# A change to a kernel

A Trainium2 kernel in raw Bass. Each change is traced through the code before it is run; then its result is given, and at the end why.

## The inputs

From the reference program:

~~~python
kernel_name = 'mk_conv_seq_d4_conv_nhwc384_r4_5c7c70'
~~~

The reference program's inputs, by name, type and shape:

~~~text
x: float32 [8, 16, 16, 96]
L0_conv_w1: float32 [16, 9, 8, 12, 12, 2]
L0_conv_b1: float32 [16, 9, 8, 12, 2]
L0_conv_norm1_w: float32 [96]
L0_conv_norm1_b: float32 [96]
L0_conv_norm2_w: float32 [96]
L0_conv_norm2_b: float32 [96]
L0_conv_mlp_w1: float32 [96, 384]
L0_conv_mlp_b1: float32 [384]
L0_conv_mlp_w2: float32 [384, 96]
L0_conv_mlp_b2: float32 [96]
L1_conv_Wu: float32 [96, 192]
L1_conv_bu: float32 [192]
L1_conv_Wv: float32 [96, 192]
L1_conv_bv: float32 [192]
L1_conv_Wo: float32 [192, 96]
L1_conv_bo: float32 [96]
L1_conv_r1_pw: float32 [1, 128]
L1_conv_r1_pb: float32 [128]
L1_conv_r1_lw: float32 [3, 128, 128]
L1_conv_r1_lb: float32 [3, 128]
L1_conv_r1_ow: float32 [128, 192]
L1_conv_r1_ob: float32 [192]
L1_conv_r2_pw: float32 [1, 128]
L1_conv_r2_pb: float32 [128]
L1_conv_r2_lw: float32 [3, 128, 128]
L1_conv_r2_lb: float32 [3, 128]
L1_conv_r2_ow: float32 [128, 192]
L1_conv_r2_ob: float32 [192]
L2_conv_ln_g: float32 [96]
L2_conv_ln_b: float32 [96]
L2_conv_w_in: float32 [384, 96]
L2_conv_w_out: float32 [96, 192]
L2_conv_f_wih_fw: float32 [288, 192]
L2_conv_f_whh_fw: float32 [288, 96]
L2_conv_f_bih_fw: float32 [288]
L2_conv_f_bhh_fw: float32 [288]
L2_conv_f_wih_rv: float32 [288, 192]
L2_conv_f_whh_rv: float32 [288, 96]
L2_conv_f_bih_rv: float32 [288]
L2_conv_f_bhh_rv: float32 [288]
L2_conv_b_wih_fw: float32 [288, 192]
L2_conv_b_whh_fw: float32 [288, 96]
L2_conv_b_bih_fw: float32 [288]
L2_conv_b_bhh_fw: float32 [288]
L2_conv_b_wih_rv: float32 [288, 192]
L2_conv_b_whh_rv: float32 [288, 96]
L2_conv_b_bih_rv: float32 [288]
L2_conv_b_bhh_rv: float32 [288]
L3_conv_ln_g: float32 [96]
L3_conv_ln_b: float32 [96]
L3_conv_w_in: float32 [384, 96]
L3_conv_w_out: float32 [96, 192]
L3_conv_f_wih_fw: float32 [288, 192]
L3_conv_f_whh_fw: float32 [288, 96]
L3_conv_f_bih_fw: float32 [288]
L3_conv_f_bhh_fw: float32 [288]
L3_conv_f_wih_rv: float32 [288, 192]
L3_conv_f_whh_rv: float32 [288, 96]
L3_conv_f_bih_rv: float32 [288]
L3_conv_f_bhh_rv: float32 [288]
L3_conv_b_wih_fw: float32 [288, 192]
L3_conv_b_whh_fw: float32 [288, 96]
L3_conv_b_bih_fw: float32 [288]
L3_conv_b_bhh_fw: float32 [288]
L3_conv_b_wih_rv: float32 [288, 192]
L3_conv_b_whh_rv: float32 [288, 96]
L3_conv_b_bih_rv: float32 [288]
L3_conv_b_bhh_rv: float32 [288]
~~~

## The kernel

This version passes the check below. Parts that the changes do not touch are left out, as marked.

~~~python
from contextlib import ExitStack
import numpy as np
import concourse.bass as bass
from concourse import mybir
F32 = mybir.dt.float32
F16 = mybir.dt.float16
ALU = mybir.AluOpType
ACT = mybir.ActivationFunctionType
P = 128
BATCH, SIDE, C = 8, 16, 96
SEQ = SIDE * SIDE
TOKENS = BATCH * SEQ
TILES = TOKENS // P
HALVES = SEQ // P
BANK = 512
# ... lines 16 to 20 left out
FQ = FREQS // QUARTERS
COMPLEX = 2 * BLOCK
HIDDEN = 4 * C
CHUNKS = 2
D1 = CHUNKS * C
LAGS = 2 * SIDE - 1
RPE = 128
DEPTH = 3
GRUS = ("f_%s_fw", "b_%s_rv", "f_%s_rv", "b_%s_fw")
GATES = 3
STEPS = 16
CHUNK_COUNT = SEQ // STEPS
RING = 2 * STEPS
GROUPS = 2
AFTER_0 = 0.6
PER = 2 * BATCH
def flat(ap):
    return ap.rearrange("p a b -> p (a b)")
# ... lines 39 to 41 left out
    def __init__(self, nc, ctx, name, stream, out, eps, centred=True):
        sb = lambda n, shape: ctx.enter_context(nc.sbuf_tensor(f"{name}_{n}", shape, F32))
        sem = lambda n: ctx.enter_context(nc.semaphore(f"{name}_{n}"))
        self.stream, self.out, self.eps, self.centred = stream, out, eps, centred
        self.stats = sb("stats", [P, TILES, 6])
        self.moments = sb("moments", [P, TILES, 2])
        self.power = sb("power", [P, TILES])
        self.exponent = sb("exponent", [P, TILES])
        self.guess = sb("guess", [P, TILES])
        self.work = sb("work", [P, TILES])
        self.rstd = sb("rstd", [P, TILES])
        self.chained = sem("chained")
        self.power_ready = sem("power_ready")
        self.guess_ready = sem("guess_ready")
        self.rows_ready = sem("rows_ready")
def norm_vector(e, n):
    count = 0
    def link(ins):
        nonlocal count
        count += 1
        ins.then_inc(n.chained, 1)
        e.wait_ge(n.chained, count)
    e.memset(n.exponent[:], -0.5).then_inc(n.power_ready, 1)
    for i in range(TILES):
        last = e.bn_stats(n.stats[:, i, :], n.stream[:, i, :])
    link(last)
    for i in range(TILES):
        last = e.bn_aggr(n.moments[:, i, :], n.stats[:, i, :])
# ... lines 70 to 82 left out
    for i in range(TILES):
# ... lines 84 to 89 left out
        ins.then_inc(n.rows_ready, 1)
def norm_gpsimd(e, n):
    e.wait_ge(n.power_ready, 2)
    e.tensor_tensor(n.guess[:], n.power[:], n.exponent[:], ALU.pow).then_inc(n.guess_ready, 1)
def transposes(e, n, ident, banks, turned):
# ... lines 95 to 101 stand in the diff
        w_raw = sb("w_raw", [C, FREQS * COMPLEX])
        w_for = [sb("w_for_re", [C, FREQS, 32]), sb("w_for_im", [C, FREQS, 32])]
        bias = sb("bias", [P, FQ * BLOCKS])
        dft = sb("dft", [P, HALVES, 2 * FREQS])
# ... lines 106 to 112 stand in the diff
        by_freq = spread[0:FQ].rearrange("p f n b -> p (f n b)")[:, 0:BATCH * BLOCKS * QUARTERS * COMPLEX]\
            .rearrange("p (b n m) -> p b n m", b=BATCH, n=BLOCKS)
        shift0 = sb("shift0", [C, 1])
        loaded = sem("loaded")
        w_loaded = sem("w_loaded")
        chained = sem("chained")
# ... lines 119 to 127 left out
        turned = sem("turned")
        turn_saved_v = sem("turn_saved_v")
        turn_saved_s = sem("turn_saved_s")
        inverted = sem("inverted")
# ... lines 132 to 141 stand in the diff
                e.dma_start(dft[:], d["dft"]).then_inc(loaded, 16)
                e.dma_start(mask[:], d["mask"]).then_inc(loaded, 16)
# ... lines 144 to 157 stand in the diff
                e.tensor_scalar(shift0[:], affine[:, 1:2], float(SIDE), None, ALU.mult).then_inc(chained, 1)
                e.wait_ge(evacuated, BATCH)
                e.wait_ge(chained, 1)
                e.tensor_scalar(spectrum[:, 0, :], spectrum[:, 0, :], shift0[:], None, ALU.add).then_inc(shifted, 1)
                e.wait_ge(shifted, 1)
                for n in range(0, BLOCKS, 2):
                    e.tensor_scalar(spread[:, :, n, :], spectrum[:], mask[:, n:n + 1], None, ALU.mult)\
# ... lines 165 to 170 stand in the diff
                        ins = e.tensor_tensor(
                            mixed[:, :, f].rearrange("p (n b) -> p n b", b=BATCH),
# ... lines 173 to 178 stand in the diff
                    src = banks[m % 8][0:FQ, :].rearrange("p (b j m) -> p b j m", b=4, j=QUARTERS)[:, :, :, 0:COMPLEX]
                    dst = by_freq[:, b0:b0 + 4, n, :].rearrange("p b (j m) -> p b j m", j=QUARTERS)
                    e.tensor_copy(dst, src).then_inc(turn_saved_v, 1)
# ... lines 182 to 219 left out
            def _(e):
                e.wait_ge(loaded, 48)
                for b in range(BATCH):
# ... lines 223 to 227 left out
                    last.then_inc(transformed, 1)
                e.wait_ge(w_ready, 5)
# ... lines 230 to 235 stand in the diff
                            last = e.matmul(banks[k][32 * j:32 * j + 32, f8 * 64:(f8 + 1) * 64],
                                            w_for[part][:, freq, :], flat(spread[:, 2 * freq + part, :, :]),
                                            start=(part == 0), stop=(part == 1), skip_group_check=True)
                    if f8 == 7 or f == FQ - 1:
                        last.then_inc(products, 1)
                for m in range(16):
                    n, b0 = m // 2, 4 * (m % 2)
                    e.wait_ge(relu_done, n + 1)
                    if m >= 8:
                        e.wait_ge(turn_saved_v if m % 2 == 0 else turn_saved_s, (m - 8) // 2 + 1)
                    for b in range(4):
                        last = e.transpose(banks[m % 8][0:FQ, b * P:(b + 1) * P], mixed[:, n * BATCH + b0 + b, :], ident[:])
                    last.then_inc(turned, 1)
                e.wait_ge(turn_saved_v, 8)
                e.wait_ge(turn_saved_s, 8)
                for g in range(4):
                    half, pair = g // 2, g % 2
                    out = banks[g][:, 0:4 * C].rearrange("p (b n o) -> p b n o", b=4, n=BLOCKS)
                    for k in range(2 * QUARTERS):
                        j, part = divmod(k, 2)
# ... lines 256 to 262 stand in the diff
        sem = lambda n: ctx.enter_context(nc.semaphore("mlp_" + n))
        KH = HIDDEN // P
        NB = TOKENS // BANK
# ... lines 266 to 269 left out
        loaded, turned, scaled = sem("loaded"), sem("turned"), sem("scaled")
        up, activated, down, added, base = sem("up"), sem("activated"), sem("down"), sem("added"), sem("base")
        norm = Norm(nc, ctx, "mlpn", spatial, rows, 1e-5)
        with nc.Block() as block:
            @block.sync
            def _(e):
                for dst, name in ((w1, "L0_mlp_w1"), (w2, "L0_mlp_w2"), (b1, "L0_mlp_b1"), (b2, "L0_mlp_b2"), (affine, "L0_norm2")):
                    e.dma_start(dst[:], d[name]).then_inc(loaded, 16)
            @block.gpsimd
            def _(e):
                norm_gpsimd(e, norm)
                e.wait_ge(loaded, 80)
                e.tensor_tensor(residual[:], residual[:], b2[:].unsqueeze(1).to_broadcast([P, TILES, C]), ALU.add)\
                    .then_inc(base, 1)
            @block.vector
            def _(e):
                norm_vector(e, norm)
                e.wait_ge(base, 1)
                for k in range(NB):
                    e.wait_ge(down, k + 1)
                    e.tensor_tensor(stream[:, 4 * k:4 * k + 4, :], residual[:, 4 * k:4 * k + 4, :],
                                    banks[6 + k % 2][:, 0:4 * C].rearrange("p (t c) -> p t c", c=C), ALU.add)\
                        .then_inc(added, 1)
# ... lines 293 to 307 left out
            def _(e):
                transposes(e, norm, ident, banks, turned)
                e.wait_ge(scaled, NB)
                for k in range(NB + 1):
# ... lines 312 to 318 left out
                    if k >= 1:
                        q = k - 1
                        e.wait_ge(activated, KH * k)
                        if q >= 2:
                            e.wait_ge(added, q - 1)
                        for t in range(4):
                            for m in range(KH):
                                last = e.matmul(banks[6 + q % 2][:, t * C:(t + 1) * C],
# ... lines 327 to 425 stand in the diff
    n = SIDE - abs(lag)
    to, of = (slice(lag, SIDE), slice(0, n)) if lag >= 0 else (slice(0, n), slice(-lag, SIDE))
    return to, of
def toeplitz(nc, d, stream, ident, coef, weights):
    with ExitStack() as ctx:
        sb = lambda n, shape, dt=F32: ctx.enter_context(nc.sbuf_tensor("l1_" + n, shape, dt))
        sem = lambda n: ctx.enter_context(nc.semaphore("l1_" + n))
        NB = TOKENS // BANK
        NDIAG = 4
        rows = sb("rows", [P, TILES, C])
# ... lines 436 to 439 left out
        acc = sb("acc", [C, CHUNKS, TOKENS])
        diag = sb("diag", [C, NDIAG, C])
        base = sb("base", [P, TILES, C])
        loaded, turned, copied = sem("loaded"), sem("turned"), sem("copied")
        uv_done, v_ready, u_ready = sem("uv_done"), sem("v_ready"), sem("u_ready")
        diag_ready, diag_used, conv_done = sem("diag_ready"), sem("diag_used"), sem("conv_done")
        acc_step, summed, gated, projected, added, based = (sem("acc_step"), sem("summed"), sem("gated"),
                                                            sem("projected"), sem("added"), sem("based"))
        norm = Norm(nc, ctx, "l1n", stream, rows, 1e-6, centred=False)
        splits = [WeightSplit(nc, ctx, w) for w in weights]
        banks = [ctx.enter_context(nc.psum_tensor(f"l1_bank{i}", [P, BANK], F32)) for i in range(8)]
        def bank_of(uv, m, k):
            return 4 + (4 * (2 * uv + m) + k) % 4
        with nc.Block() as block:
            @block.sync
            def _(e):
                for dst, name in ((w_uv, "L1_w_uv"), (b_uv, "L1_b_uv"), (w_o, "L1_w_o"), (b_o, "L1_b_o")):
                    e.dma_start(dst[:], d[name]).then_inc(loaded, 16)
                for split in splits:
                    split.load(e, d)
# ... lines 460 to 476 left out
            def _(e):
                norm_vector(e, norm)
                steps = 0
                for m in range(CHUNKS):
                    e.wait_ge(v_ready, NB * (m + 1))
                    for i, (axis, lag) in enumerate(DVE_LAGS):
# ... lines 483 to 492 left out
                        e.wait_ge(acc_step, steps)
                        e.scalar_tensor_tensor(out=row(to, acc), in0=row(of, v), scalar=a, in1=row(to, acc),
                                               op0=ALU.mult, op1=ALU.add).then_inc(acc_step, 1)
                        steps += 1
                    e.wait_ge(acc_step, steps)
                    for k in range(NB):
                        cols = slice(k * BANK, (k + 1) * BANK)
                        e.wait_ge(conv_done, m + 1)
                        e.tensor_tensor(acc[:, m, cols], acc[:, m, cols], banks[4 * m + k][0:C, :], ALU.add)\
                            .then_inc(summed, 1)
                    e.wait_ge(summed, NB * (m + 1))
                    e.wait_ge(u_ready, NB * (m + 1))
                    e.tensor_tensor(v[:, m, :], acc[:, m, :], u[:, m, :], ALU.mult).then_inc(gated, 1)
                e.wait_ge(based, 1)
                for k in range(NB):
                    e.wait_ge(projected, k + 1)
                    e.tensor_tensor(stream[:, 4 * k:4 * k + 4, :], base[:, 4 * k:4 * k + 4, :],
                                    banks[k][:, 0:4 * C].rearrange("p (t c) -> p t c", c=C), ALU.add)\
                        .then_inc(added, 1)
            @block.scalar
            def _(e):
                for k in range(NB):
                    e.wait_ge(turned, 4 * k + 4)
# ... lines 516 to 529 left out
            def _(e):
# ... lines 531 to 547 left out
                for m in range(CHUNKS):
                    for i, (axis, lag) in enumerate(PE_LAGS):
                        e.wait_ge(diag_ready, m * len(PE_LAGS) + i + 1)
                        to, of = shifted(v, axis, lag)
                        for k in range(NB):
# ... lines 553 to 558 left out
                            last = e.matmul(row(to, dst), diag[:, (m * len(PE_LAGS) + i) % NDIAG, :], row(of, src),
                                            start=(i == 0), stop=(i == len(PE_LAGS) - 1))
                        last.then_inc(diag_used, 1)
                    e.wait_ge(diag_used, (m + 1) * len(PE_LAGS))
                    e.sem_inc(conv_done, 1)
                e.wait_ge(gated, CHUNKS)
                for k in range(NB):
                    for t in range(4):
                        tile = 4 * k + t
                        for m in range(CHUNKS):
                            last = e.matmul(banks[k][:, t * C:(t + 1) * C], v[:, m, tile * P:(tile + 1) * P], w_o[:, m, :],
                                            start=(m == 0), stop=(m == CHUNKS - 1))
                    last.then_inc(projected, 1)
class GruWeights:
    def __init__(self, nc, ctx, layer):
        n = len(GRUS) * GATES
        self.layer = layer
        self.hidden = ctx.enter_context(nc.sbuf_tensor(f"{layer}_w_hidden", [C + 1, 2, n, P], F16))
        self.input = ctx.enter_context(nc.sbuf_tensor(f"{layer}_w_input", [C + 1, 2, CHUNKS, n, P], F16))
class WeightSplit:
    def __init__(self, nc, ctx, weights):
        n = len(GRUS) * GATES
        layer = weights.layer
        hidden_raw = ctx.enter_context(nc.sbuf_tensor(f"{layer}_w_hidden_raw", [C + 1, n, P], F32))
        input_raw = ctx.enter_context(nc.sbuf_tensor(f"{layer}_w_input_raw", [C + 1, CHUNKS, n, P], F32))
        self.raw = ((hidden_raw, f"{layer}_whh", weights.hidden), (input_raw, f"{layer}_wih", weights.input))
        self.loaded = ctx.enter_context(nc.semaphore(f"{layer}_w_raw_loaded"))
        self.hi_ready = ctx.enter_context(nc.semaphore(f"{layer}_w_hi_ready"))
        self.lo_ready = ctx.enter_context(nc.semaphore(f"{layer}_w_lo_ready"))
    def load(self, e, d):
        for raw, name, _ in self.raw:
            e.dma_start(raw[:], d[name]).then_inc(self.loaded, 16)
    def hi(self, e):
        e.wait_ge(self.loaded, 32)
        for raw, _, parts in self.raw:
            e.activation(parts[:, 0], raw[:], ACT.Copy).then_inc(self.hi_ready, 1)
    def lo(self, e):
        for i, (raw, _, parts) in enumerate(self.raw):
            e.wait_ge(self.hi_ready, i + 1)
            e.tensor_tensor(parts[:, 1], raw[:], parts[:, 0], ALU.subtract).then_inc(self.lo_ready, 1)
def gru_layer(nc, d, layer, stream, ident, weights, out_dram=None):
    with ExitStack() as outer:
        sbo = lambda n, shape, dt=F32: outer.enter_context(nc.sbuf_tensor(f"{layer}_{n}", shape, dt))
        gate = sbo("gate", [C, CHUNKS, TOKENS])
        history = sbo("history", [C, SEQ, GROUPS, PER])
# ... lines 604 to 612 left out
def gru_input(nc, d, layer, stream, ident, forward, backward, gate, w_out, w_loaded):
    with ExitStack() as ctx:
        sb = lambda n, shape, dt=F32: ctx.enter_context(nc.sbuf_tensor(f"{layer}i_{n}", shape, dt))
        sem = lambda n: ctx.enter_context(nc.semaphore(f"{layer}i_{n}"))
        NB = TOKENS // BANK
        TB = BANK // BATCH
        rows = sb("rows", [P, TILES, C])
# ... lines 620 to 622 left out
        loaded, turned, scaled, projected = sem("loaded"), sem("turned"), sem("scaled"), sem("projected")
        hi_ready, lo_ready, gate_ready, filled, reversed_ = (sem("hi_ready"), sem("lo_ready"), sem("gate_ready"),
                                                                    sem("filled"), sem("reversed"))
        norm = Norm(nc, ctx, f"{layer}n", stream, rows, 1e-5)
        banks = [ctx.enter_context(nc.psum_tensor(f"{layer}i_bank{i}", [P, BANK], F32)) for i in range(8)]
# ... lines 628 to 631 left out
            def _(e):
                e.dma_start(w_in[:], d[f"{layer}_w_in"]).then_inc(loaded, 16)
                e.dma_start(affine[:], d[f"{layer}_ln"]).then_inc(loaded, 16)
                e.dma_start(w_out[:], d[f"{layer}_w_out"]).then_inc(w_loaded, 16)
            @block.gpsimd
            def _(e):
                norm_gpsimd(e, norm)
                e.wait_ge(norm.guess_ready, 1)
                for i, x in enumerate((forward, backward)):
                    for part in range(2):
                        e.memset(x[0:C, part, :, SEQ:, :], 0.0).then_inc(filled, 1)
                        e.wait_ge(filled, 4 * i + 2 * part + 1)
                        e.memset(x[C:C + 1, part, 1, :, :], 1.0 - part).then_inc(filled, 1)
                        e.wait_ge(filled, 4 * i + 2 * part + 2)
            @block.vector
            def _(e):
                norm_vector(e, norm)
                for i, (m, k) in enumerate(order[:INNER]):
                    cols = slice(k * TB, (k + 1) * TB)
                    e.wait_ge(hi_ready, i + 1)
                    e.tensor_tensor(forward[0:C, 1, m, cols, :], banks[4 + i % 4][0:C, :].rearrange("p (t b) -> p t b", b=BATCH),
                                    forward[0:C, 0, m, cols, :], ALU.subtract).then_inc(lo_ready, 1)
                e.wait_ge(lo_ready, INNER)
                for part in range(2):
                    for m in range(CHUNKS):
                        e.tensor_copy(backward[0:C, part, m, 0:SEQ, :], forward[0:C, part, m, SEQ - 1::-1, :]).then_inc(reversed_, 1)
# ... lines 658 to 674 left out
            def _(e):
                transposes(e, norm, ident, banks, turned)
                e.wait_ge(loaded, 32)
                e.wait_ge(scaled, NB)
                x_all = flat(xT[:])
                for i, (m, k) in enumerate(order):
                    if i >= 4:
                        done = i - 3
                        e.wait_ge(lo_ready, min(done, INNER))
                        if done > INNER:
                            e.wait_ge(gate_ready, done - INNER)
                    e.matmul(banks[4 + i % 4][0:C, :], w_in[:, m * C:(m + 1) * C], x_all[:, k * BANK:(k + 1) * BANK],
                             start=True, stop=True).then_inc(projected, 1)
def gru_steps(nc, layer, weights, forward, backward, history):
    with ExitStack() as ctx:
        sb = lambda n, shape, dt=F32: ctx.enter_context(nc.sbuf_tensor(f"{layer}s_{n}", shape, dt))
        sem = lambda n: ctx.enter_context(nc.semaphore(f"{layer}s_{n}"))
        pairs = lambda n, shape, dt=F32: [sb(f"{n}{g}", shape, dt) for g in range(GROUPS)]
# ... lines 693 to 714 stand in the diff
                done = 0
                def prepare(ins):
                    nonlocal done
                    done += 1
                    ins.then_inc(prepared, 1)
# ... lines 720 to 766 stand in the diff
                e.wait_ge(prepared, 1)
                e.activation(warm[:], warm[:], ACT.Sigmoid)
                e.wait_ge(prepared, PREPARED)
                with e.Fori(0, TURNS):
                    for q in range(RING):
                        p, s = divmod(q, STEPS)
# ... lines 773 to 786 stand in the diff
                with e.Fori(0, TURNS) as turn:
                    for p in range(2):
                        chunk = turn * 2 + p
# ... lines 790 to 799 stand in the diff
            @block.tensor
            def _(e):
# ... lines 802 to 826 left out
                with e.Fori(0, TURNS) as turn:
                    for q in range(RING):
# ... lines 829 to 833 left out
                        for g in range(GROUPS):
# ... lines 835 to 841 stand in the diff
                            e.wait_ge(hi_ready[g], q + 1)
# ... lines 843 to 846 left out
                            e.wait_ge(lo_ready[g], q + 1)
                            for gate in (2, 0, 1):
# ... lines 849 to 860 stand in the diff
        sem = lambda n: ctx.enter_context(nc.semaphore(f"{layer}o_{n}"))
        NB = TOKENS // BANK
        y = sb("y", [C, CHUNKS, SEQ, BATCH])
        s_tok = sb("s_tok", [C, CHUNKS, BATCH, SEQ])
        summed, silu_done, gated, projected, added, stored = (sem("summed"), sem("silu_done"), sem("gated"),
                                                             sem("projected"), sem("added"), sem("stored"))
        banks = [ctx.enter_context(nc.psum_tensor(f"{layer}o_bank{i}", [P, BANK], F32)) for i in range(NB)]
# ... lines 868 to 887 left out
            def _(e):
                for m in range(CHUNKS):
                    e.wait_ge(summed, m + 1)
                    for h in range(2):
                        part = y[:, m, h * P:(h + 1) * P, :]
                        e.activation(part, part, ACT.Silu).then_inc(silu_done, 1)
            @block.tensor
            def _(e):
                e.wait_ge(w_loaded, 16)
                e.wait_ge(gated, 2 * CHUNKS)
                for k in range(NB):
                    for t in range(4):
                        b, half = divmod(4 * k + t, HALVES)
                        for m in range(CHUNKS):
                            last = e.matmul(banks[k][:, t * C:(t + 1) * C], s_tok[:, m, b, half * P:(half + 1) * P], w_out[:, m, :],
                                            start=(m == 0), stop=(m == CHUNKS - 1))
                    last.then_inc(projected, 1)
            if out_dram is not None:
                @block.sync
                def _(e):
                    for k in range(NB):
                        e.wait_ge(added, k + 1)
                        e.dma_start(out_dram[:, 4 * k:4 * k + 4, :], stream[:, 4 * k:4 * k + 4, :]).then_inc(stored, 16)
                    e.wait_ge(stored, 16 * NB)
def build(nc, d, out):
    with ExitStack() as ctx:
        stream = ctx.enter_context(nc.sbuf_tensor("stream", [P, TILES, C], F32))
        ident = ctx.enter_context(nc.sbuf_tensor("ident", [P, P], F32))
        coef = ctx.enter_context(nc.sbuf_tensor("coef", [C, CHUNKS, 2, LAGS], F32))
        loaded_x = ctx.enter_context(nc.semaphore("loaded_x"))
        with nc.Block() as block:
            @block.sync
# ... lines 920 to 927 stand in the diff
        gru_layer(nc, d, "L3", stream, ident, weights[1], out.rearrange("(t p) c -> p t c", p=P))
# ... lines 929 to 938 left out
    pos = np.arange(1 - SIDE, SIDE).reshape(1, LAGS)
# ... lines 940 to 968 left out
    for layer in ("L2", "L3"):
# ... lines 970 to 995 left out
~~~

## The check

Each version is built for the chip and then run in the instruction-level simulator with its race detector on. The run must end, and the outputs must be finite and agree with the reference within bounds. A version can fail by a data race, a semaphore race, a deadlock, NaN or inf, wrong values, a read of memory that it has not written, or a refusal by the build. The simulator fills memory that was never written with NaN and refuses most reads of bytes that still belong to an earlier tile.

## Change 1, to the kernel above

~~~diff
--- before.py
+++ after.py
@@ -95,7 +95,14 @@
     for i in range(TILES):
         e.wait_ge(n.rows_ready, i + 1)
         e.transpose(banks[i // 4][0:C, (i % 4) * P:(i % 4 + 1) * P], n.out[:, i, :], ident[:]).then_inc(turned, 1)
-def fourier(nc, d, stream, ident, loaded_x, x_bytes):
+def fourier(nc, d, stream, ident, coef, loaded_x, x_bytes):
+    with ExitStack() as ctx:
+        rows, spatial, residual = (ctx.enter_context(nc.sbuf_tensor("l0_" + n, [P, TILES, C], F32))
+                                   for n in ("rows", "spatial", "residual"))
+        banks = [ctx.enter_context(nc.psum_tensor(f"l0_bank{i}", [P, BANK], F32)) for i in range(8)]
+        mix_frequencies(nc, d, stream, ident, coef, loaded_x, x_bytes, rows, spatial, residual, banks)
+        mlp(nc, d, stream, spatial, residual, rows, banks, ident)
+def mix_frequencies(nc, d, stream, ident, coef, loaded_x, x_bytes, rows, spatial, residual, banks):
     with ExitStack() as ctx:
         sb = lambda n, shape, dt=F32: ctx.enter_context(nc.sbuf_tensor("l0_" + n, shape, dt))
         sem = lambda n: ctx.enter_context(nc.semaphore("l0_" + n))
@@ -106,7 +113,6 @@
         idft = sb("idft", [FQ, QUARTERS * 2 * HALVES, P])
         mask = sb("mask", [C, BLOCKS])
         affine = sb("affine", [C, 2])
-        rows = sb("rows", [P, TILES, C])
         spectrum = sb("spectrum", [C, 2 * FREQS, BATCH])
         spread = sb("spread", [C, 2 * FREQS, BLOCKS, BATCH])
         mixed = sb("mixed", [P, BLOCKS * BATCH, FQ])
@@ -132,10 +138,8 @@
         stream_s = sem("stream_s")
         xs_ready = sem("xs_ready")
         norm = Norm(nc, ctx, "l0n", stream, rows, 1e-5)
-        spatial = sb("spatial", [P, TILES, C])
-        residual = sb("residual", [P, TILES, C])
-        banks = [ctx.enter_context(nc.psum_tensor(f"l0_bank{i}", [P, BANK], F32)) for i in range(8)]
         PRODUCT_BANKS = -(-FQ // 8)
+        rpe = Coefficients(nc, ctx, coef, ident, banks[PRODUCT_BANKS:])
         with nc.Block() as block:
             @block.sync
             def _(e):
@@ -144,14 +148,17 @@
                 e.dma_start(affine[:], d["L0_norm1"]).then_inc(loaded, 16)
                 e.dma_start(w_raw[:], d["L0_w1"]).then_inc(w_loaded, 16)
                 e.dma_start(bias[:], d["L0_b1"]).then_inc(w_loaded, 16)
+                rpe.load(e, d)
                 e.dma_start(idft[:], d["idft"]).then_inc(w_loaded, 16)
             @block.gpsimd
             def _(e):
                 for w in w_for:
                     e.memset(w[:, :, COMPLEX:32], 0.0).then_inc(w_ready, 1)
                 norm_gpsimd(e, norm)
+                rpe.guesses(e)
             @block.vector
             def _(e):
+                rpe.prepare(e)
                 e.wait_ge(loaded_x, x_bytes)
                 norm_vector(e, norm)
                 e.wait_ge(loaded, 48)
@@ -165,6 +172,9 @@
                         .then_inc(spread_ready, 1)
                 bias_v = bias[:].rearrange("p (f n) -> p f n", n=BLOCKS)
                 for k in range(PRODUCT_BANKS):
+                    if k <= DEPTH:
+                        rpe.normalise(e, k)
+                        rpe.turned_copy(e, k)
                     f0, f1 = 8 * k, min(FQ, 8 * k + 8)
                     e.wait_ge(products, k + 1)
                     for f in range(f0, f1):
@@ -173,6 +183,7 @@
                             banks[k][:, (f - f0) * 64:(f - f0 + 1) * 64].rearrange("p (n b) -> p n b", b=BATCH),
                             bias_v[:, f, :].unsqueeze(2).to_broadcast([P, BLOCKS, BATCH]), ALU.add)
                     ins.then_inc(biased, 1)
+                rpe.finish(e)
                 for m in range(0, 16, 2):
                     e.wait_ge(turned, m + 1)
                     n, b0 = m // 2, 4 * (m % 2)
@@ -230,6 +241,12 @@
                 e.wait_ge(spread_ready, BLOCKS)
                 for f in range(FQ):
                     k, f8 = divmod(f, 8)
+                    if f8 == 0 and k <= DEPTH:
+                        rpe.layer(e, k)
+                    if f8 == 5 and k <= DEPTH:
+                        rpe.turn(e, k)
+                    if f == FQ - 1:
+                        rpe.output(e)
                     for part in range(2):
                         for j in range(QUARTERS):
                             freq = j * FQ + f
@@ -256,7 +273,6 @@
                         rhs = by_freq[:, 4 * pair:4 * pair + 4, :, j * COMPLEX + part:(j + 1) * COMPLEX:2]
                         last = e.matmul(out, idft[:, k * HALVES + half, :], rhs, start=(k == 0), stop=(k == 2 * QUARTERS - 1))
                     last.then_inc(inverted, 1)
-        mlp(nc, d, stream, spatial, residual, rows, banks, ident)
 def mlp(nc, d, stream, spatial, residual, rows, banks, ident):
     with ExitStack() as ctx:
         sb = lambda n, shape, dt=F32: ctx.enter_context(nc.sbuf_tensor("mlp_" + n, shape, dt))
@@ -327,99 +343,100 @@
                                                 hidden[:, q % 2, m, t * P:(t + 1) * P], w2[:, m, :],
                                                 start=(m == 0), stop=(m == KH - 1))
                         last.then_inc(down, 1)
-def coefficients(nc, d, coef, ident, constants_loaded, constants_bytes):
-    with ExitStack() as ctx:
+class Coefficients:
+    def __init__(self, nc, ctx, coef, ident, banks):
         sb = lambda n, shape, dt=F32: ctx.enter_context(nc.sbuf_tensor("rpe_" + n, shape, dt))
         sem = lambda n: ctx.enter_context(nc.semaphore("rpe_" + n))
-        pos = sb("pos", [1, LAGS])
-        ones = sb("ones", [1, LAGS])
-        rows = sb("rows", [1, 2, 2 + DEPTH, RPE])
-        lw = sb("lw", [RPE, 2, DEPTH * RPE])
-        ow = sb("ow", [RPE, 2, D1])
-        ob = sb("ob", [C, 2, CHUNKS])
-        x = sb("x", [LAGS, 2, RPE])
-        stats = sb("stats", [LAGS, 2, 6])
-        moments = sb("moments", [LAGS, 2, 2])
-        power, guess, work, exponent = (sb("power", [LAGS, 2]), sb("guess", [LAGS, 2]), sb("work", [LAGS, 2]),
-                                        sb("exponent", [LAGS, 2]))
-        y = sb("y", [LAGS, 2, RPE])
-        y_turned = sb("y_turned", [RPE, 2, LAGS])
-        layer_bank = ctx.enter_context(nc.psum_tensor("rpe_layer", [LAGS, 2, RPE], F32))
-        turn_bank = ctx.enter_context(nc.psum_tensor("rpe_turn", [RPE, 2, LAGS], F32))
-        out_bank = ctx.enter_context(nc.psum_tensor("rpe_out", [C, CHUNKS, 2, LAGS], F32))
-        loaded, chained, product = sem("loaded"), sem("chained"), sem("product")
-        power_ready, guessed, y_ready, turned, y_saved = (sem("power_ready"), sem("guessed"), sem("y_ready"),
-                                                          sem("turned"), sem("y_saved"))
-        with nc.Block() as block:
-            @block.sync
-            def _(e):
-                for dst, name in ((pos, "pos"), (rows, "rpe_rows"), (lw, "rpe_lw"), (ow, "rpe_ow"), (ob, "rpe_ob")):
-                    e.dma_start(dst[:], d[name]).then_inc(loaded, 16)
-            @block.tensor
-            def _(e):
-                e.wait_ge(loaded, 80)
-                e.wait_ge(constants_loaded, constants_bytes)
-                e.wait_ge(chained, 1)
-                for i in range(DEPTH + 1):
-                    for a in range(2):
-                        if i == 0:
-                            e.matmul(layer_bank[:, a, :], pos[:], rows[:, a, 0, :], start=True, stop=False)
-                        else:
-                            e.matmul(layer_bank[:, a, :], y_turned[:, a, :], lw[:, a, (i - 1) * RPE:i * RPE],
-                                     start=True, stop=False)
-                        e.matmul(layer_bank[:, a, :], ones[:], rows[:, a, 1 + i, :], start=False, stop=True)\
-                            .then_inc(product, 1)
-                    e.wait_ge(y_ready, 2 * i + 2)
-                    for a in range(2):
-                        e.transpose(turn_bank[:, a, :], y[:, a, :], ident[0:LAGS, 0:LAGS]).then_inc(turned, 1)
-                    e.wait_ge(y_saved, i + 1)
-                for a in range(2):
-                    for m in range(CHUNKS):
-                        e.matmul(out_bank[:, m, a, :], ow[:, a, m * C:(m + 1) * C], y_turned[:, a, :],
-                                 start=True, stop=True).then_inc(product, 1)
-            @block.gpsimd
-            def _(e):
-                for i in range(DEPTH + 1):
-                    e.wait_ge(power_ready, i + 2)
-                    e.tensor_tensor(guess[:], power[:], exponent[:], ALU.pow).then_inc(guessed, 1)
-            @block.vector
-            def _(e):
-                count = 0
-                def link(ins):
-                    nonlocal count
-                    count += 1
-                    ins.then_inc(chained, 1)
-                    e.wait_ge(chained, count)
-                link(e.memset(ones[:], 1.0))
-                e.memset(exponent[:], -0.5).then_inc(power_ready, 1)
-                for i in range(DEPTH + 1):
-                    e.wait_ge(product, 2 * i + 2)
-                    if i == 0:
-                        link(e.tensor_scalar(x[:], layer_bank[:], 0.0, None, ALU.max))
-                    else:
-                        link(e.tensor_copy(x[:], layer_bank[:]))
-                    for a in range(2):
-                        last = e.bn_stats(stats[:, a, :], x[:, a, :])
-                    link(last)
-                    for a in range(2):
-                        last = e.bn_aggr(moments[:, a, :], stats[:, a, :])
-                    link(last)
-                    link(e.tensor_tensor(work[:], moments[:, :, 0], moments[:, :, 0], ALU.mult))
-                    e.scalar_tensor_tensor(out=power[:], in0=moments[:, :, 1], scalar=1e-6, in1=work[:],
-                                           op0=ALU.add, op1=ALU.add).then_inc(power_ready, 1)
-                    e.wait_ge(guessed, i + 1)
-                    link(e.tensor_tensor(work[:], guess[:], guess[:], ALU.mult))
-                    link(e.tensor_tensor(work[:], work[:], power[:], ALU.mult))
-                    link(e.tensor_scalar(work[:], work[:], -0.5, 1.5, ALU.mult, ALU.add))
-                    link(e.tensor_tensor(work[:], work[:], guess[:], ALU.mult))
-                    for a in range(2):
-                        e.tensor_scalar(y[:, a, :], x[:, a, :], 0.0, work[:, a:a + 1], ALU.max, ALU.mult).then_inc(y_ready, 1)
-                    e.wait_ge(turned, 2 * i + 2)
-                    e.tensor_copy(y_turned[:], turn_bank[:]).then_inc(y_saved, 1)
-                e.wait_ge(product, 2 * DEPTH + 2 + 2 * CHUNKS)
-                e.tensor_tensor(coef[:], out_bank[:], ob[:].rearrange("p a m -> p m a").unsqueeze(3)
-                                .to_broadcast([C, CHUNKS, 2, LAGS]), ALU.add)
-PE_LAGS = [(axis, lag) for axis, lags in ((0, range(-3, 4)), (1, range(-3, 4))) for lag in lags]
+        self.coef, self.ident = coef, ident
+        self.pos = sb("pos", [1, LAGS])
+        self.ones = sb("ones", [1, LAGS])
+        self.rows = sb("rows", [1, 2, 2 + DEPTH, RPE])
+        self.lw = sb("lw", [RPE, 2, DEPTH * RPE])
+        self.ow = sb("ow", [RPE, 2, D1])
+        self.ob = sb("ob", [C, 2, CHUNKS])
+        self.x = sb("x", [LAGS, 2, RPE])
+        self.stats = sb("stats", [LAGS, 2, 6])
+        self.moments = sb("moments", [LAGS, 2, 2])
+        self.power, self.guess, self.work, self.exponent = (sb("power", [LAGS, 2]), sb("guess", [LAGS, 2]),
+                                                            sb("work", [LAGS, 2]), sb("exponent", [LAGS, 2]))
+        self.y = sb("y", [LAGS, 2, RPE])
+        self.y_turned = sb("y_turned", [RPE, 2, LAGS])
+        self.layer_bank = banks[0][0:LAGS, 0:2 * RPE].rearrange("p (a f) -> p a f", a=2)
+        self.turn_bank = banks[1][0:RPE, 0:2 * LAGS].rearrange("p (a f) -> p a f", a=2)
+        self.out_bank = banks[2][0:C, 0:CHUNKS * 2 * LAGS].rearrange("p (m a f) -> p m a f", m=CHUNKS, a=2)
+        self.loaded, self.chained, self.product = sem("loaded"), sem("chained"), sem("product")
+        self.power_ready, self.guessed, self.y_ready = sem("power_ready"), sem("guessed"), sem("y_ready")
+        self.turned, self.y_saved = sem("turned"), sem("y_saved")
+        self.links = 0
+    def load(self, e, d):
+        for dst, name in ((self.pos, "pos"), (self.rows, "rpe_rows"), (self.lw, "rpe_lw"), (self.ow, "rpe_ow"), (self.ob, "rpe_ob")):
+            e.dma_start(dst[:], d[name]).then_inc(self.loaded, 16)
+    def layer(self, e, i):
+        if i == 0:
+            e.wait_ge(self.loaded, 80)
+            e.wait_ge(self.chained, 1)
+        else:
+            e.wait_ge(self.y_saved, i)
+        for a in range(2):
+            if i == 0:
+                e.matmul(self.layer_bank[:, a, :], self.pos[:], self.rows[:, a, 0, :], start=True, stop=False)
+            else:
+                e.matmul(self.layer_bank[:, a, :], self.y_turned[:, a, :], self.lw[:, a, (i - 1) * RPE:i * RPE],
+                         start=True, stop=False)
+            e.matmul(self.layer_bank[:, a, :], self.ones[:], self.rows[:, a, 1 + i, :], start=False, stop=True)\
+                .then_inc(self.product, 1)
+    def turn(self, e, i):
+        e.wait_ge(self.y_ready, 2 * i + 2)
+        for a in range(2):
+            e.transpose(self.turn_bank[:, a, :], self.y[:, a, :], self.ident[0:LAGS, 0:LAGS]).then_inc(self.turned, 1)
+    def output(self, e):
+        e.wait_ge(self.y_saved, DEPTH + 1)
+        for a in range(2):
+            for m in range(CHUNKS):
+                e.matmul(self.out_bank[:, m, a, :], self.ow[:, a, m * C:(m + 1) * C], self.y_turned[:, a, :],
+                         start=True, stop=True).then_inc(self.product, 1)
+    def guesses(self, e):
+        for i in range(DEPTH + 1):
+            e.wait_ge(self.power_ready, i + 2)
+            e.tensor_tensor(self.guess[:], self.power[:], self.exponent[:], ALU.pow).then_inc(self.guessed, 1)
+    def link(self, e, ins):
+        self.links += 1
+        ins.then_inc(self.chained, 1)
+        e.wait_ge(self.chained, self.links)
+    def prepare(self, e):
+        self.link(e, e.memset(self.ones[:], 1.0))
+        e.memset(self.exponent[:], -0.5).then_inc(self.power_ready, 1)
+    def normalise(self, e, i):
+        x, power, guess, work, moments = self.x, self.power, self.guess, self.work, self.moments
+        e.wait_ge(self.product, 2 * i + 2)
+        if i == 0:
+            self.link(e, e.tensor_scalar(x[:], self.layer_bank, 0.0, None, ALU.max))
+        else:
+            self.link(e, e.tensor_copy(x[:], self.layer_bank))
+        for a in range(2):
+            last = e.bn_stats(self.stats[:, a, :], x[:, a, :])
+        self.link(e, last)
+        for a in range(2):
+            last = e.bn_aggr(moments[:, a, :], self.stats[:, a, :])
+        self.link(e, last)
+        self.link(e, e.tensor_tensor(work[:], moments[:, :, 0], moments[:, :, 0], ALU.mult))
+        e.scalar_tensor_tensor(out=power[:], in0=moments[:, :, 1], scalar=1e-6, in1=work[:],
+                               op0=ALU.add, op1=ALU.add).then_inc(self.power_ready, 1)
+        e.wait_ge(self.guessed, i + 1)
+        self.link(e, e.tensor_tensor(work[:], guess[:], guess[:], ALU.mult))
+        self.link(e, e.tensor_tensor(work[:], work[:], power[:], ALU.mult))
+        self.link(e, e.tensor_scalar(work[:], work[:], -0.5, 1.5, ALU.mult, ALU.add))
+        self.link(e, e.tensor_tensor(work[:], work[:], guess[:], ALU.mult))
+        for a in range(2):
+            e.tensor_scalar(self.y[:, a, :], x[:, a, :], 0.0, work[:, a:a + 1], ALU.max, ALU.mult).then_inc(self.y_ready, 1)
+    def turned_copy(self, e, i):
+        e.wait_ge(self.turned, 2 * i + 2)
+        e.tensor_copy(self.y_turned[:], self.turn_bank).then_inc(self.y_saved, 1)
+    def finish(self, e):
+        e.wait_ge(self.product, 2 * DEPTH + 2 + 2 * CHUNKS)
+        e.tensor_tensor(self.coef[:], self.out_bank, self.ob[:].rearrange("p a m -> p m a").unsqueeze(3)
+                        .to_broadcast([C, CHUNKS, 2, LAGS]), ALU.add)
+PE_LAGS = [(axis, lag) for axis, lags in ((0, range(-4, 4)), (1, range(-4, 4))) for lag in lags]
 PE_LAGS.sort(key=lambda al: al != (0, 0))
 DVE_LAGS = [(axis, lag) for axis in range(2) for lag in sorted(range(1 - SIDE, SIDE), key=abs) if (axis, lag) not in PE_LAGS]
 def shifted(v, axis, lag):
@@ -693,22 +710,21 @@
         each = lambda n: [sem(f"{n}{g}") for g in range(GROUPS)]
         reset = pairs("reset", [C, 2, PER, 2])
         cand = pairs("cand", [C, 2, PER, 2])
-        update = pairs("update", [C, 2, PER, 3])
-        WIDE = 3 * PER
-        terms = pairs("terms", [C, RING, WIDE + 2])
-        h_hi = pairs("h_hi", [C + 1, 2, PER, 3], F16)
+        keep = pairs("keep", [C, 2, PER])
+        renew = pairs("renew", [C, 2, PER, 2])
+        terms = pairs("terms", [C, 2, PER, 2])
+        states = pairs("states", [C, RING, PER, 2])
+        h_hi = pairs("h_hi", [C + 1, 2, PER, 2], F16)
         h_lo = pairs("h_lo", [C, 2, PER], F16)
         rz = [[ctx.enter_context(nc.psum_tensor(f"{layer}s_rz{g}{p}", [P, STEPS, 2, PER], F32)) for p in range(2)] for g in range(GROUPS)]
         nn = [[ctx.enter_context(nc.psum_tensor(f"{layer}s_nn{g}{p}", [P, STEPS, PER, 2], F32)) for p in range(2)] for g in range(GROUPS)]
         warm = sb("warm", [C, 1])
         prepared = sem("prepared")
-        gates_summed, reset_ready = each("gates_summed"), each("reset_ready")
-        cand_ready, tanh_ready = each("cand_ready"), each("tanh_ready")
-        hi_ready, state_ready, lo_ready = each("hi_ready"), each("state_ready"), each("lo_ready")
+        gates_summed, activated, cand_ready = each("gates_summed"), each("activated"), each("cand_ready")
+        updated, hi_ready, lo_ready = each("updated"), each("hi_ready"), each("lo_ready")
         chunk_done, chunk_saved, ring_free = sem("chunk_done"), sem("chunk_saved"), sem("ring_free")
-        PREPARED = 1 + 6 * GROUPS + 2 * GROUPS
+        PREPARED = 1 + 7 * GROUPS
         TURNS = SEQ // RING
-        ring_of = lambda g, q: terms[g][:, q % RING, :]
         with nc.Block() as block:
             @block.vector
             def _(e):
@@ -720,47 +736,57 @@
                     e.wait_ge(prepared, done)
                 prepare(e.memset(warm[:], 0.0))
                 for g in range(GROUPS):
-                    for buffer in (reset[g], update[g], terms[g], h_hi[g], h_lo[g]):
+                    for buffer in (reset[g], renew[g], terms[g], states[g], h_hi[g], h_lo[g]):
                         prepare(e.memset(buffer[:], 0.0))
                     prepare(e.memset(h_hi[g][C:C + 1], 1.0))
-                for g in range(GROUPS):
-                    for x in range(2):
-                        prepare(e.memset(update[g][:, x, :, 1], -1.0))
-                for s in (state_ready[1], hi_ready[0], hi_ready[1], lo_ready[0]):
-                    e.sem_inc(s, 1)
+                for s, n in ((updated[1], 2), (hi_ready[0], 1), (hi_ready[1], 1), (lo_ready[0], 1)):
+                    e.sem_inc(s, n)
+                BEFORE = (0, 2)
                 def candidate(g, q):
                     p, s = divmod(q, STEPS)
                     x = q % 2
-                    e.wait_ge(reset_ready[g], q + 1)
+                    e.wait_ge(activated[g], 3 * q + 1)
                     e.tensor_tensor_scan(flat(cand[g][:, x]), flat(reset[g][:, x]), flat(nn[g][p][0:C, s]), 0.0,
                                          ALU.mult, ALU.add).then_inc(cand_ready[g], 1)
+                def kept_part(g, q):
+                    x = q % 2
+                    e.wait_ge(activated[g], 3 * q + 2)
+                    e.tensor_tensor(terms[g][:, x, :, 1], keep[g][:, x], states[g][:, (q - 1) % RING, :, 1], ALU.mult)\
+                        .then_inc(updated[g], 1)
                 def new_state(g, q):
                     x = q % 2
-                    e.wait_ge(tanh_ready[g], q + 1)
-                    e.tensor_tensor_scan(flat(h_hi[g][0:C, x]), flat(update[g][:, x]), ring_of(g, q)[:, 1:1 + WIDE], 0.0,
+                    e.wait_ge(activated[g], 3 * q + 3)
+                    e.wait_ge(updated[g], 2 * q + 1 + BEFORE[g])
+                    e.tensor_tensor_scan(flat(h_hi[g][0:C, x]), flat(renew[g][:, x]), flat(terms[g][:, x]), 0.0,
                                          ALU.mult, ALU.add).then_inc(hi_ready[g], 1)
-                    e.tensor_tensor_scan(ring_of(g, q + 1)[:, 0:WIDE], flat(update[g][:, x]), ring_of(g, q)[:, 1:1 + WIDE], 0.0,
-                                         ALU.mult, ALU.add).then_inc(state_ready[g], 1)
-                def rest(g, q, count):
-                    e.wait_ge(state_ready[g], count)
-                    e.tensor_tensor(h_lo[g][:, q % 2], ring_of(g, q + 1)[:, 2:2 + WIDE:3], h_hi[g][0:C, q % 2, :, 2],
+                    e.tensor_tensor_scan(flat(states[g][:, q % RING]), flat(renew[g][:, x]), flat(terms[g][:, x]), 0.0,
+                                         ALU.mult, ALU.add).then_inc(updated[g], 1)
+                    if q == RING - 1:
+                        e.sem_inc(activated[g], -3 * RING)
+                def rest(g, q):
+                    e.wait_ge(updated[g], 2 * q + 2 + BEFORE[g])
+                    e.tensor_tensor(h_lo[g][:, q % 2], states[g][:, q % RING, :, 1], h_hi[g][0:C, q % 2, :, 1],
                                     ALU.subtract).then_inc(lo_ready[g], 1)
                 with e.Fori(0, TURNS):
                     for q in range(RING):
                         if q % STEPS == 0:
                             e.wait_ge(ring_free, q // STEPS + 1)
+                        if q == STEPS:
+                            e.sem_inc(ring_free, -2)
                         candidate(0, q)
-                        rest(1, q - 1, q + 1)
+                        rest(1, q - 1)
+                        kept_part(0, q)
                         if q % STEPS == 0:
                             e.sem_inc(chunk_done, 1)
                         new_state(0, q)
-                        rest(0, q, q + 1)
+                        rest(0, q)
                         candidate(1, q)
+                        kept_part(1, q)
                         new_state(1, q)
-                    for s in (*reset_ready, *tanh_ready, *state_ready):
-                        e.sem_inc(s, -RING)
-                    e.sem_inc(ring_free, -2)
-                rest(1, -1, 1)
+                        if q == RING - 1:
+                            for g in range(GROUPS):
+                                e.sem_inc(updated[g], -2 * RING)
+                rest(1, -1)
                 e.sem_inc(chunk_done, 1)
             @block.scalar
             def _(e):
@@ -773,14 +799,15 @@
                         x = q % 2
                         for g in range(GROUPS):
                             e.wait_ge(gates_summed[g], q + 1)
-                            e.activation(reset[g][:, x, :, 1], rz[g][p][0:C, s, 0], ACT.Sigmoid).then_inc(reset_ready[g], 1)
-                            e.activation(update[g][:, x, :, 2], rz[g][p][0:C, s, 1], ACT.Sigmoid)
+                            e.activation(reset[g][:, x, :, 1], rz[g][p][0:C, s, 0], ACT.Sigmoid).then_inc(activated[g], 1)
+                            e.activation(keep[g][:, x], rz[g][p][0:C, s, 1], ACT.Sigmoid).then_inc(activated[g], 1)
+                            e.activation(renew[g][:, x, :, 1], rz[g][p][0:C, s, 1], ACT.Sigmoid, scale=-1.0)
+                            if q == RING - 1:
+                                e.sem_inc(gates_summed[g], -RING)
                             e.wait_ge(cand_ready[g], q + 1)
-                            places = ring_of(g, q)[:, 1:1 + WIDE].rearrange("p (a b) -> p a b", b=3)[:, :, 0::2]
-                            e.activation(places, cand[g][:, x, :, 1:2].to_broadcast([C, PER, 2]), ACT.Tanh)\
-                                .then_inc(tanh_ready[g], 1)
-                    for s in (*gates_summed, *cand_ready):
-                        e.sem_inc(s, -RING)
+                            e.activation(terms[g][:, x, :, 0], cand[g][:, x, :, 1], ACT.Tanh).then_inc(activated[g], 1)
+                            if q == RING - 1:
+                                e.sem_inc(cand_ready[g], -RING)
             @block.gpsimd
             def _(e):
                 e.sem_inc(ring_free, 2)
@@ -790,10 +817,8 @@
                         first = chunk * STEPS
                         e.wait_ge(chunk_done, chunk + 2)
                         for g in range(GROUPS):
-                            e.tensor_copy(history[:, bass.ds(first, STEPS - 1), g, :],
-                                          terms[g][:, p * STEPS + 1:(p + 1) * STEPS, 2:2 + WIDE:3])
-                            last = e.tensor_copy(history[:, bass.ds(first + STEPS - 1, 1), g, :],
-                                                 terms[g][:, (p + 1) * STEPS % RING, None, 2:2 + WIDE:3])
+                            last = e.tensor_copy(history[:, bass.ds(first, STEPS), g, :],
+                                                 states[g][:, p * STEPS:(p + 1) * STEPS, :, 1])
                         last.then_inc(chunk_saved, 1)
                         e.wait_ge(chunk_saved, chunk + 1)
                         e.sem_inc(ring_free, 1)
@@ -835,7 +860,7 @@
                             def add(gate, wp, xp, j):
                                 mine = slice(j * BATCH, (j + 1) * BATCH)
                                 rows = C if xp else C + 1
-                                rhs = h_lo[g][:, x, mine] if xp else h_hi[g][:, x, mine, 2]
+                                rhs = h_lo[g][:, x, mine] if xp else h_hi[g][:, x, mine, 1]
                                 dst = nn[g][p][:, s, mine, 0] if gate == 2 else rz[g][p][:, s, gate, mine]
                                 return e.matmul(dst, weights.hidden[0:rows, wp, GATES * (2 * g + j) + gate, :], rhs,
                                                 start=False, stop=False, skip_group_check=True)
@@ -849,12 +874,13 @@
                                 for j in range(2):
                                     last = add(gate, 0, 1, j)
                             last.then_inc(gates_summed[g], 1)
+                            if q == RING - 1:
+                                e.sem_inc(hi_ready[g], -RING)
+                                e.sem_inc(lo_ready[g], -RING)
                             due = round((s + (AFTER_0 if g == 0 else 1)) * len(ahead) / STEPS)
                             for product in ahead[sent:due]:
                                 run(product)
                             sent = due
-                    for s in (*hi_ready, *lo_ready):
-                        e.sem_inc(s, -RING)
 def gru_output(nc, layer, stream, gate, history, w_out, w_loaded, out_dram):
     with ExitStack() as ctx:
         sb = lambda n, shape, dt=F32: ctx.enter_context(nc.sbuf_tensor(f"{layer}o_{n}", shape, dt))
@@ -920,8 +946,7 @@
             def _(e):
                 e.dma_start(ident[:], d["ident"]).then_inc(loaded_x, 16)
                 e.dma_start(stream[:], d["x"].rearrange("(t p) c -> p t c", p=P)).then_inc(loaded_x, 16)
-        coefficients(nc, d, coef, ident, loaded_x, 32)
-        fourier(nc, d, stream, ident, loaded_x, 32)
+        fourier(nc, d, stream, ident, coef, loaded_x, 32)
         weights = [GruWeights(nc, ctx, layer) for layer in ("L2", "L3")]
         toeplitz(nc, d, stream, ident, coef, weights)
         gru_layer(nc, d, "L2", stream, ident, weights[0])
~~~

### Trace

1. Inventory.
- `fourier` becomes a wrapper that owns `rows`, `spatial`, `residual` and `banks`. `mix_frequencies` is a separate scope, and `mlp` runs after it.
- The rpe code becomes class `Coefficients`, with `layer_bank`, `turn_bank` and `out_bank` placed in `banks[PRODUCT_BANKS:]`. Calls are spread over the sync, gpsimd, vector and tensor streams.
- `PE_LAGS` goes from 7+7 to 8+8 entries.
- `gru_steps`: `update` and the old `terms` ring become `keep`, `renew`, `terms` and `states`. Semaphores become `activated` and `updated`, and the resets move.
- `gpsimd` makes one history copy per group. The matmul rhs uses index 1.
- `build` no longer calls `coefficients`.

2. Space. The rpe tensors add about 12.5 KB: rows 5120, lw 3072, ow 1536, x 1024, y 1024 and small ones. `mlp` no longer sits inside the scope holding `spread` and `w_for`, so that peak shrinks by more than this (`hidden` alone looks like 2·3·512·4 = 12288 bytes). The definition of FREQS is left out. With 144 frequencies FQ is 36 and PRODUCT_BANKS is 5, leaving three banks: 5, 6 and 7. Three are asked for, so space closes.

3. Is `ident` loaded before `turn`? The old wait on `constants_loaded` is gone. `turn` waits `y_ready >= 2i+2`, incremented by the vector engine after its `e.wait_ge(loaded_x, x_bytes)`. The order is carried through, and `rows`/`pos` are covered by `wait_ge(self.loaded, 80)`. `ones` is covered by `chained >= 1`.

4. Does the interleaving of `Coefficients` deadlock?
- k=0: tensor runs `layer(0)`, giving product 2. Vector passes `product >= 2`, posts power_ready 2, gpsimd passes `i + 2 = 2`, guessed is 1, and y_ready reaches 2.
- Tensor sends f=0..4, then `turn(0)` waits y_ready 2, giving turned 2. Vector copies and y_saved is 1, then it waits products 1.
- k=1: `layer(1)` waits y_saved 1.
- k=3: product 8, y_ready 8, turned 8, y_saved 4.
- At the last f, `output` waits y_saved 4 and brings product to 12.
- `finish` waits 6+2+4 = 12. No cycle.

5. Reuse inside the rpe banks. `layer(i)` overwrites bank 5 after y_saved i, which follows the vector read of it through linked steps. `turn(i)` overwrites bank 6 after y_ready for i, later than `turned_copy(i-1)` through y_saved and product. `y_turned` is rewritten after the product wait. Earlier DFT use of the banks is finished, since `layer(0)` follows `wait_ge(spread_ready, BLOCKS)` and the vector's spread work follows `evacuated`, BATCH. These orders close.

6. Who uses banks 5, 6 and 7 next? Tensor then runs `for m in range(16)` with `e.transpose(banks[m % 8][0:FQ, b * P:(b + 1) * P], ...)`.
- m=5 writes bank 5 and m=6 writes bank 6. Their last vector reads, `normalise(3)` and `turned_copy(3)`, precede the k=3 `biased` increment, and `turned_copy(3)` is complete by y_saved 4 at `output`. Ordered.
- m=7 writes bank 7 on partitions 0..35, columns 0..511. Its last reader is `rpe.finish`: `e.tensor_tensor(self.coef[:], self.out_bank, ...)`, on partitions 0..95, columns 0..123. The bytes overlap.

7. What orders `finish` before the m=7 transposes? `finish` is issued after the last `ins.then_inc(biased, 1)` and carries no `then_inc`. Tensor at m=7 has `n = 3`, waits `relu_done >= 4`, and `if m >= 8` skips the turn_saved wait. The code raising `relu_done` is left out. The printed vector stream has biased, then `finish`, then waits on `turned`. Relu needs the biased values, not `coef`, and nothing can wait directly on an instruction with no increment.

8. Could a vector increment after `finish` reach tensor before m=7? The first is `turn_saved_v` at vector m=0, after `turned >= 1`. Tensor's first wait on it is at m=8: `(m - 8) // 2 + 1 = 1`. So the printed waits let tensor pass m=0..7 with the vector engine still at `finish`. The wait that guarded this in the old arrangement was not needed, because `rpe_out` was its own PSUM tensor in a separate block. In the opposite direction, `finish` reads what `output` wrote, and product 12 covers only that write. The read of bank 7 and the transposes' write are unordered. In practice relu work probably delays m=7, but timing is not an order. The Trainium skill's PSUM page says a TensorE write and a VectorE read in one bank and quadrant must be semaphore-guarded, and that the hardware does not arbitrate.

9. GRU setup. `prepare` runs 1 + 2·(6+1) = 15 times, matching `PREPARED = 1 + 7 * GROUPS`. `keep` is not cleared but is written by the second sigmoid before `kept_part` passes `activated >= 2`. `renew[..., 0]` stays zero. The scan gives n, then sigmoid(-z)·n + z·h, the correct update, in index 1, which the new rhs reads.

10. GRU counts.
- Group 0, q=0: activated 1, 2, 3; updated 1 after the kept part, 2 after the state.
- Group 1 starts at 2: kept gives 3, `new_state` waits 3, state gives 4, and `rest(1,0)` waits 4.
- q=16, group 0: activated waits 49, 50, 51; updated 33, 34.
- q=31, group 0: activated 96, then -96; updated 64.
- q=31, group 1: updated ends at 66, then -64. If the last scan is still pending, 65 becomes 1 and then 2, so `rest(1, -1)` waiting for 2 still needs that scan. Only the vector engine waits on it.

11. Are the early resets ordered against next-turn increments? `activated` is lowered before `rest` supplies `lo_ready`, which the next gates need. `gates_summed` is lowered before the tanh that leads to the next state. `cand_ready` is lowered before the next sigmoid increment. `hi_ready` may pass through 0 or 33 and settles at 1, with tensor as its only waiter. These hold.

12. Ring. `ring_free` starts at 2; q=0 waits 1, q=16 waits 2 and then subtracts 2, before the chunk_done that releases chunk 0. Chunk 0 saved gives 1 for the next turn's q=0, and chunk 1 gives 2 for its q=16. At chunk_done the slot-15 states of both groups were observed through `rest`. Writes of `terms` and `keep` for parity x follow completion of step q-2. Closed.

13. PE_LAGS now has 16 entries with (0, 0) still first and full width. Printed waits use `len(PE_LAGS)`. Producers of `diag_ready` are left out.

14. Weighing. The GRU rewrite closes on its counts. The one open place is bank 7: the unsignalled `finish` read against the m=7 transposes, with no printed wait between them. The forecast is a data race in the Fourier phase, met before any GRU code. The remaining doubt is the hidden producer of `relu_done`.

Verdict before the run: it fails with a data race (chance of passing: 30 in 100).

### Result

The version failed with a data race.

~~~text
PsumBankConflict: PSUM bank conflict (core 0): PE WRITE(l0_bank7) and the earlier DVE READ(l0_bank7) both use PSUM bank 7, partitions 0-31, and nothing orders them: the earlier instruction is DVE instruction #155 and engine PE is only synchronized with DVE instructions through #154.
Prior Instruction I-314 : DVE TensorTensor wait:S[rpe_product]>=12 out=[dt.float32@coef_set:[[124, 96], [1, 124]]] in=[dt.float32@l0_bank7_set:[[512, 96], [1, 124]], dt.float32@rpe_ob_set:[[4, 96], [1, 2], [2, 2], [0, 31]]] op=AluOpType.add 
Current Instruction I-794 :  PE Matmult wait:S[l0_relu_done]>=4 out=[dt.float32@l0_bank7_set:[[512, 36], [1, 128]]] in=[dt.float32@ident_set:[[128, 128], [1, 128]], dt.float32@l0_mixed_set+1008:[[2304, 128], [1, 36]]] start_tensor_calc=True stop_tensor_calc=True is_transpose=True tile_size=(128, 64) tile_position=(0, 0) 
~~~

## Trying a fix

Steps 7 and 8 found it: DVE instruction #155, reading `l0_bank7` behind `rpe_product` >= 12, is `finish`; the PE write behind `l0_relu_done` >= 4 is m=7. PE knows DVE only through #154. `finish` needs a signal that PE awaits before bank 7.

~~~diff
--- before.py
+++ after.py
@@ -259,4 +259,6 @@
                     n, b0 = m // 2, 4 * (m % 2)
                     e.wait_ge(relu_done, n + 1)
+                    if m == PRODUCT_BANKS + 2:
+                        e.wait_ge(rpe.y_saved, DEPTH + 2)
                     if m >= 8:
                         e.wait_ge(turn_saved_v if m % 2 == 0 else turn_saved_s, (m - 8) // 2 + 1)
@@ -436,5 +438,5 @@
         e.wait_ge(self.product, 2 * DEPTH + 2 + 2 * CHUNKS)
         e.tensor_tensor(self.coef[:], self.out_bank, self.ob[:].rearrange("p a m -> p m a").unsqueeze(3)
-                        .to_broadcast([C, CHUNKS, 2, LAGS]), ALU.add)
+                        .to_broadcast([C, CHUNKS, 2, LAGS]), ALU.add).then_inc(self.y_saved, 1)
 PE_LAGS = [(axis, lag) for axis, lags in ((0, range(-4, 4)), (1, range(-4, 4))) for lag in lags]
 PE_LAGS.sort(key=lambda al: al != (0, 0))
~~~

`y_saved` reaches 4 from the copies and 5 only when `finish` completes, so m=7 follows the read. `finish` waits for 12 products, all issued by `output` before the transposes, so no cycle arises. The fifth increment follows `output`'s wait for 4 through `product`, so that wait stays safe. No tensor or semaphore is added. The later convolution and GRU code remains unrun with this change and could hide another fault, chiefly in its resets. Chance of passing: 77 in 100.

The patched version passed the check.

The run confirms that the signal from `finish`, awaited at m = 7, cures the fault, and that the rest ends with correct outputs; the patched version was not run on a chip. The transposes before m = 7 are not held back. The forecast's "12 products, all issued by `output`" is false: the four `layer` calls raise `product` to 8, and `output` adds 4. No other printed place needs mending.

## Why change 1 failed

Two engines that use one PSUM bank and quadrant need an order between them, by the message; the Trainium skill's PSUM page says to guard it with a semaphore. Before the change, the coefficient read stood in the block of `coefficients`, which ended before the Fourier block began, and that order protected it. Having its own tensor did not: the eight `l0_bank` tensors of 2 KiB per partition fill PSUM, so they took over the bytes of `rpe_out` after its release.

A chip has no protection either: the two can collide, or the transpose can overwrite coefficients not yet read. Relu work may hide it in time (not run).

The trace in hindsight. The forecast was right, and steps 6 to 8 decided it. Step 8 is wrong in one reason: that `rpe_out` was its own PSUM tensor did not make a wait needless; its separate, earlier block did. The failing run settles the doubt about the left-out `relu_done` producer: it did not order the read before m = 7. It also confirms FQ = 36, which step 2 assumed from an unseen FREQS. That run stopped before the convolution and the GRU code. The patched version ran through both and passed, which bears out the counts of steps 9 to 12 and shows that the left-out producers of `diag_ready`, open in step 13, fit the 16 lags.

To carry over. When a private PSUM tensor is moved into banks that later code cycles through, find the last access to each shared bank and quadrant, and check that it, or a later compute instruction or drain of its engine, has an increment which the next access by another engine waits for, directly or through a chain. An increment on an instruction issued before that last access does not cover it.
